# A change to a kernel

A Trainium2 kernel in raw Bass. Each change is traced through the code before it is run; then its result is given, and at the end why.

## The inputs

The reference program's inputs, by name, type and shape:

~~~text
x: float32 [4, 256, 256]
ctx_512: float32 [4, 256, 64]
mask_SxS2_bk1: bool [256, 256]
mask_BxS2_bf0: bool [4, 256]
g_xattn: float32 [2]
g_ffn: float32 [2]
L0_xattn_Wq: float32 [64, 64]
L0_xattn_Wk: float32 [64, 64]
L0_xattn_gamma_raw: float32 []
L0_ffn_gate_up_proj: float32 [4, 256, 512]
L0_ffn_down_proj: float32 [4, 256, 256]
L1_xattn_Wq: float32 [64, 64]
L1_xattn_bq: float32 [64]
L1_xattn_Wk: float32 [64, 64]
L1_xattn_bk: float32 [64]
L1_ffn_gate_w: float32 [256, 64]
L1_ffn_w_gate: float32 [64, 256, 96]
L1_ffn_w_up: float32 [64, 256, 96]
L1_ffn_w_down: float32 [64, 96, 256]
~~~

## The kernel

This version passes the check below. Parts that the changes do not touch are left out, as marked.

~~~python
from contextlib import ExitStack
import concourse.bass as bass
# ... lines 3 to 8 stand in the diff
EPS = 1e-5
TOP_K_RATIO = 0.3
HEADS0 = 4
TOP_K_EXPERTS = 8
MASKED = -1e35
# ... lines 14 to 19 stand in the diff
    C = ctx_in.shape[2]
    NT = B * S // P
    HB = S // P
    NE0, _, GU = gate_up.shape
    I0 = GU // 2
    KC = D // P
    IC = I0 // P
    T = B * S
    NE, _, I1 = w_gate.shape
    HALF = T // 2
    TOPK = max(1, int(S * TOP_K_RATIO))
    ROUNDS = -(-TOPK // 8)
    SIM_SCALE = 1.0 / (float(C // HEADS0) ** 0.5 * HEADS0)
    SCORE_SCALE = float(C) ** -0.5
# ... lines 34 to 40 stand in the diff
        def sem(name):
            return stack.enter_context(nc.semaphore(name))
        ident = sb("ident", [P, P])
        xs = sb("xs", [P, NT, D])
        ctx_rows = sb("ctx_rows", [P, NT, C])
        ctx_t = sb("ctx_t", [C, T])
        w_rows = sb("w_rows", [C, 4, C])
        w_t = sb("w_t", [C, 4, C])
        bias1 = sb("bias1", [C, 2])
        proj_t = sb("proj_t", [C, 4, T])
# ... lines 51 to 53 left out
        adj = sb("adj", [P, NT, S])
# ... lines 55 to 61 left out
        tg = sb("tg", [P, 4])
# ... lines 63 to 71 left out
        base = sb("base", [P, NT, D])
        xn = sb("xn", [P, NT, D])
        xn_t = sb("xn_t", [P, KC, T])
        gu_w = sb("gu_w", [P, NE0, KC, GU])
        down_w = sb("down_w", [P, NE0, IC, D])
        silu0 = sb("silu0", [P, 2, BANK])
        h0_t = sb("h0_t", [P, 2, IC, T // NE0])
        y0_t = sb("y0_t", [P, KC, T])
        row_max = sb("row_max", [P, NT])
        exp_bias = sb("exp_bias", [P, NT])
        row_sum = sb("row_sum", [P, NT])
        inv_sum = sb("inv_sum", [P, NT])
        live = sb("live", [P, NT])
        router = sb("router", [P, KC, NE])
        l_max = sb("l_max", [P, NT, 8])
        l_neg = sb("l_neg", [P, NT])
        e_top = sb("e_top", [P, NT, 8])
# ... lines 89 to 102 stand in the diff
        bank_filled = sem("bank_filled")
        act_evac, dve_evac = sem("act_evac"), sem("dve_evac")
        tanh_ready = sem("tanh_ready")
        coef_ready = sem("coef_ready")
        dve_step = sem("dve_step")
        pen_step, pen_ready = sem("pen_step"), sem("pen_ready")
        topk_ready, sig_ready, adj_ready = sem("topk_ready"), sem("sig_ready"), sem("adj_ready")
        base_ready = sem("base_ready")
        var_ready, eps_added, rstd_ready = sem("var_ready"), sem("eps_added"), sem("rstd_ready")
        ab_ready = sem("ab_ready")
        xn_ready = sem("xn_ready")
# ... lines 114 to 125 stand in the diff
            return len(fills) - 1
        F_CTX = [add_fill("ctx", "act"), add_fill("ctx", "dve")]
        F_W = add_fill("w", "dve")
        F_PROJ = [add_fill("proj", "act" if i % 2 else "dve") for i in range(4 * 2)]
        F_SIM = [add_fill("sim", "act" if i % 2 else "dve") for i in range(B)]
        F_SCORE = [add_fill("score", "act") for i in range(B)]
        F_ADJT = [add_fill("adjt", "dve") for i in range(B)]
        F_XNT = [add_fill("xnt", "act" if i % 2 else "dve") for i in range(B)]
        F_GU = []
        F_DOWN = []
        for e in range(NE0):
            F_GU.append((add_fill("gate", "act"), add_fill("up", "dve")))
            if e:
                F_DOWN.append(add_fill("down", "act"))
        F_DOWN.append(add_fill("down", "act"))
# ... lines 141 to 147 stand in the diff
            eng.wait_ge(act_evac if who == "act" else dve_evac, n)
        def bank(i):
            return psum[:, i % N_BANKS, :]
        def xn_t_view(k, b, permuted):
            if permuted:
                return xn_t[:, k].rearrange("p (e b g) -> p e b g", e=NE0, b=B)[:, :, b, :]
            return xn_t[:, k, b * S:(b + 1) * S]
# ... lines 155 to 160 stand in the diff
            sp.dma_start(ctx_rows[:], ctx_f).then_inc(ld["ctx"], 16)
            for i, w in enumerate((wq0, wk0, wq1, wk1)):
                sp.dma_start(w_rows[:, i, :], w).then_inc(ld["w"], 16)
            sp.dma_start(bias1[:, 0:1], bq1.rearrange("(c a) -> c a", a=1)).then_inc(ld["bias"], 16)
            sp.dma_start(bias1[:, 1:2], bk1.rearrange("(c a) -> c a", a=1)).then_inc(ld["bias"], 16)
            sp.dma_start(xs[:], x_f).then_inc(ld["x"], 16)
            sp.dma_start(gates[:, 0:2], g_xattn.rearrange("(a n) -> a n", a=1).to_broadcast([P, 2])).then_inc(ld["gates"], 16)
            sp.dma_start(gates[:, 2:4], g_ffn.rearrange("(a n) -> a n", a=1).to_broadcast([P, 2])).then_inc(ld["gates"], 16)
            sp.dma_start(gates[:, 4:5], gamma_raw.to_broadcast([P, 1])).then_inc(ld["gates"], 16)
            sp.dma_start(mask_s8[:], mask_ss.rearrange("(h p) m -> p h m", p=P)).then_inc(ld["ms"], 16)
            sp.dma_start(mask_b8[:].rearrange("p b s -> p (b s)"), mask_bs.rearrange("(a b) s -> a (b s)", a=1).to_broadcast([P, B * S])).then_inc(ld["mb"], 16)
            for e in range(NE0):
                sp.dma_start(gu_w[:, e], gate_up[e].rearrange("(k p) n -> p k n", p=P)).then_inc(ld["gu"], 16)
# ... lines 174 to 196 stand in the diff
        def _(pool):
            pool.memset(ident[:], 0.0).then_inc(ident_zero, 1)
            pool.wait_ge(ident_zero, 1)
            pool.affine_select(out=ident[:], in_=ident[:], compare_op=ALU.not_equal, fill=1.0, base=0,
# ... lines 201 to 206 stand in the diff
            pool.tensor_scalar(pen_b[:], mask_b8[:], MASKED, None, ALU.mult).then_inc(pen_step, 1)
            pool.wait_ge(pen_step, 3)
            def inverse_deviation(n):
                pool.wait_ge(var_ready, NT * (n + 1))
                pool.tensor_scalar(var_eps[:, n], mv[:, n, :, 1], EPS, None, ALU.add).then_inc(eps_added, 1)
                pool.wait_ge(eps_added, n + 1)
                pool.tensor_tensor(rstd[:, n], var_eps[:, n], minus_half[:], ALU.pow).then_inc(rstd_ready, 1)
            inverse_deviation(0)
            for b in range(B):
                for h in range(HB):
# ... lines 217 to 222 stand in the diff
                if i >= N_BANKS:
                    emptied(pe, i - N_BANKS)
            pe.wait_ge(ident_ready, 1)
            pe.wait_ge(ld["ctx"], 16)
            for half in range(2):
                i = F_CTX[half]
                begin(i)
                for t in range(NT // 2):
                    last = pe.transpose(bank(i)[0:C, t * P:(t + 1) * P], ctx_rows[:, half * (NT // 2) + t, :], ident[:])
                last.then_inc(bank_filled, 1)
            pe.wait_ge(ld["w"], 64)
            for i in range(4):
                last = pe.transpose(bank(F_W)[0:C, i * C:(i + 1) * C], w_rows[:, i, :], ident[0:C, 0:C])
            last.then_inc(bank_filled, 1)
# ... lines 237 to 239 left out
            for w in range(4):
                for half in range(2):
                    i = F_PROJ[w * 2 + half]
                    begin(i)
                    pe.matmul(bank(i)[0:C, :], w_t[:, w, :], ctx_t[:, half * HALF:(half + 1) * HALF],
                              start=True, stop=True).then_inc(bank_filled, 1)
            for layer, fill in ((0, F_SIM), (1, F_SCORE)):
                for n in range(4):
                    emptied(pe, F_PROJ[layer * 4 + n])
                for b in range(B):
                    i = fill[b]
                    begin(i)
                    for h in range(HB):
                        t = b * HB + h
                        last = pe.matmul(bank(i)[:, h * S:(h + 1) * S], proj_t[:, 2 * layer, t * P:(t + 1) * P],
                                         proj_t[:, 2 * layer + 1, b * S:(b + 1) * S], start=True, stop=True)
                    last.then_inc(bank_filled, 1)
            for b in range(B):
# ... lines 258 to 260 left out
                for h in range(HB):
                    for m in range(HB):
                        last = pe.transpose(bank(i)[:, h * S + m * P:h * S + (m + 1) * P],
                                            adj[:, b * HB + m, h * P:(h + 1) * P], ident[:])
                last.then_inc(bank_filled, 1)
            def transpose_normed(fill, ready):
                for b in range(B):
                    i = fill[b]
                    begin(i)
                    pe.wait_ge(xn_ready, ready + HB * (b + 1))
                    for k in range(KC):
                        for h in range(HB):
                            last = pe.transpose(bank(i)[:, k * S + h * P:k * S + (h + 1) * P],
                                                xn[:, b * HB + h, k * P:(k + 1) * P], ident[:])
                    last.then_inc(bank_filled, 1)
# ... lines 276 to 280 left out
            TE = T // NE0
            def expert_down0(e):
# ... lines 283 to 285 left out
                for hc in range(KC):
                    for ic in range(IC):
                        last = pe.matmul(bank(i)[:, hc * TE:(hc + 1) * TE], down_w[:, e, ic, hc * P:(hc + 1) * P],
                                         h0_t[:, e % 2, ic, :], start=ic == 0, stop=ic == IC - 1)
                last.then_inc(bank_filled, 1)
            for e in range(NE0):
                for part in range(2):
                    i = F_GU[e][part]
                    begin(i)
                    for ic in range(IC):
                        for k in range(KC):
                            c = part * I0 + ic * P
                            last = pe.matmul(bank(i)[:, ic * TE:(ic + 1) * TE], gu_w[:, e, k, c:c + P],
                                             xn_t[:, k, e * TE:(e + 1) * TE], start=k == 0, stop=k == KC - 1)
                    last.then_inc(bank_filled, 1)
# ... lines 301 to 305 left out
            for b in range(B):
                i = F_YT[b]
                begin(i)
                for h in range(HB):
                    for k in range(KC):
                        t = b * HB + h
                        last = pe.transpose(bank(i)[:, h * D + k * P:h * D + (k + 1) * P],
                                            y0_t[:, k, t * P:(t + 1) * P], ident[:])
                last.then_inc(bank_filled, 1)
            transpose_normed(F_XNT2, NT)
            pe.wait_ge(ld["router"], 16)
            for b in range(B):
                i = F_LOGIT[b]
                begin(i)
                for h in range(HB):
                    t = b * HB + h
                    for k in range(KC):
# ... lines 323 to 367 stand in the diff
            act.activation(tg[:], gates[:, 0:4], ACT.Tanh).then_inc(tanh_ready, 1)
            act.activation(gam[:], gates[:, 4:5], ACT.Sigmoid).then_inc(tanh_ready, 1)
            def filled(i):
                act.wait_ge(bank_filled, i + 1)
            filled(F_CTX[0])
            act.copy(ctx_t[:, 0:HALF], bank(F_CTX[0])[0:C, :]).then_inc(act_evac, 1)
            for n in (1, 3, 5, 7):
                w, half = n // 2, n % 2
                i = F_PROJ[n]
                filled(i)
                dst = proj_t[:, w, half * HALF:(half + 1) * HALF]
                if w < 2:
                    act.copy(dst, bank(i)[0:C, :]).then_inc(act_evac, 1)
                else:
                    act.wait_ge(ld["bias"], 32)
                    act.activation(dst, bank(i)[0:C, :], ACT.Identity, bias=bias1[:, w - 2:w - 1]).then_inc(act_evac, 1)
            for b in (1, 3):
                filled(F_SIM[b])
                act.mul(sim[:, b * HB:(b + 1) * HB, :].rearrange("p h s -> p (h s)"), bank(F_SIM[b]), SIM_SCALE).then_inc(act_evac, 1)
            for b in range(B):
                filled(F_SCORE[b])
                act.mul(scores[:, b * HB:(b + 1) * HB, :].rearrange("p h s -> p (h s)"), bank(F_SCORE[b]), SCORE_SCALE).then_inc(act_evac, 1)
            for b in range(B):
                emptied(act, F_SIM[b])
                act.activation(adj[:, b * HB:(b + 1) * HB, :], sim[:, b * HB:(b + 1) * HB, :], ACT.Sigmoid).then_inc(sig_ready, 1)
            act.wait_ge(ab_ready, 1)
            for t in range(NT):
                act.activation(base[:, t], xs[:, t], ACT.Identity, bias=a_shift[:, t:t + 1], scale=a_scale[:, t:t + 1]).then_inc(base_ready, 1)
            def evacuate_xnt(fill, permuted):
                for b in (1, 3):
                    filled(fill[b])
                    for k in range(KC):
                        last = act.copy(xn_t_view(k, b, permuted), xn_bank_view(fill[b], k, permuted))
                    last.then_inc(act_evac, 1)
            evacuate_xnt(F_XNT, True)
            def evacuate_down(e):
                filled(F_DOWN[e])
                for k in range(KC):
                    last = act.copy(y0_t[:, k].rearrange("p (n e) -> p e n", e=NE0)[:, e],
                                    bank(F_DOWN[e])[:, k * (T // NE0):(k + 1) * (T // NE0)])
                last.then_inc(act_evac, 1)
            for e in range(NE0):
# ... lines 410 to 412 left out
                act.activation(silu0[:, e % 2], bank(F_GU[e][0]), ACT.Silu).then_inc(act_evac, 1)
# ... lines 414 to 416 left out
            for t in range(NT):
                act.wait_ge(ebias_ready, t + 1)
                act.activation(work[:, t], work[:, t], ACT.Exp, bias=exp_bias[:, t:t + 1], scale=rstd[:, 2, t:t + 1],
                               accum_out=row_sum[:, t:t + 1]).then_inc(exp_ready, 1)
            evacuate_xnt(F_XNT2, False)
            for b in range(B):
                filled(F_LOGIT[b])
                act.copy(e_rest[:, b * HB:(b + 1) * HB].rearrange("p h n -> p (h n)"), bank(F_LOGIT[b])[:, 0:HB * NE]).then_inc(act_evac, 1)
# ... lines 425 to 438 stand in the diff
            def link(ins):
                steps[0] += 1
                ins.then_inc(dve_step, 1)
                dve.wait_ge(dve_step, steps[0])
            def filled(i):
                dve.wait_ge(bank_filled, i + 1)
            def statistics(n):
                for t in range(NT):
                    last = dve.bn_stats(stats[:, t], xs[:, t])
                link(last)
                for t in range(NT):
                    dve.bn_aggr(mv[:, n, t], stats[:, t]).then_inc(var_ready, 1)
            filled(F_CTX[1])
            dve.tensor_copy(ctx_t[:, HALF:T], bank(F_CTX[1])[0:C, :]).then_inc(dve_evac, 1)
            filled(F_W)
            dve.tensor_copy(w_t[:].rearrange("p w c -> p (w c)"), bank(F_W)[0:C, 0:4 * C]).then_inc(dve_evac, 1)
            for n in (0, 2, 4, 6):
                w, half = n // 2, n % 2
# ... lines 457 to 459 left out
                if w < 2:
                    dve.tensor_copy(dst, bank(i)[0:C, :]).then_inc(dve_evac, 1)
                else:
                    dve.wait_ge(ld["bias"], 32)
                    dve.tensor_scalar(dst, bank(i)[0:C, :], bias1[:, w - 2:w - 1], None, ALU.add).then_inc(dve_evac, 1)
            for b in (0, 2):
                filled(F_SIM[b])
                dve.tensor_scalar(sim[:, b * HB:(b + 1) * HB, :].rearrange("p h s -> p (h s)"), bank(F_SIM[b]), SIM_SCALE, None,
                                  ALU.mult).then_inc(dve_evac, 1)
# ... lines 469 to 478 left out
            dve.tensor_tensor(a_shift[:], a_shift[:], mv[:, 0, :, 0], ALU.mult).then_inc(ab_ready, 1)
            for t in range(NT):
# ... lines 481 to 488 left out
                dve.scalar_tensor_tensor(out=adj[:, t], in0=sim[:, t], scalar=kth, in1=adj[:, t], op0=ALU.is_ge,
                                         op1=ALU.mult).then_inc(adj_ready, 1)
            for b in range(B):
                two = slice(b * HB, (b + 1) * HB)
                filled(F_ADJT[b])
                dve.tensor_tensor(adj[:, two].rearrange("p h s -> p (h s)"), adj[:, two].rearrange("p h s -> p (h s)"),
                                  bank(F_ADJT[b]), ALU.add).then_inc(dve_evac, 1)
                emptied(dve, F_ADJT[b])
                dve.wait_ge(base_ready, HB * (b + 1))
                last = dve.scalar_tensor_tensor(out=xs[:, two], in0=adj[:, two], scalar=coef[:, 1:2], in1=base[:, two],
                                                op0=ALU.mult, op1=ALU.add)
            link(last)
            def normalise(n):
                dve.wait_ge(rstd_ready, n + 1)
                for t in range(NT):
                    dve.tensor_scalar(xn[:, t], xs[:, t], mv[:, n, t, 0:1], rstd[:, n, t:t + 1], ALU.subtract,
                                      ALU.mult).then_inc(xn_ready, 1)
            def evacuate_xnt(fill, permuted):
                for b in (0, 2):
                    filled(fill[b])
                    for k in range(KC):
                        last = dve.tensor_copy(xn_t_view(k, b, permuted), xn_bank_view(fill[b], k, permuted))
                    last.then_inc(dve_evac, 1)
# ... lines 512 to 515 left out
            for e in range(NE0):
                emptied(dve, F_GU[e][0])
                filled(F_GU[e][1])
                if e >= 2:
                    dve.wait_ge(bank_filled, F_DOWN[e - 2] + 1)
                dve.tensor_tensor(h0_t[:, e % 2].rearrange("p i t -> p (i t)"), silu0[:, e % 2], bank(F_GU[e][1]),
                                  ALU.mult).then_inc(dve_evac, 1)
                emptied(dve, F_GU[e][1])
                dve.sem_inc(h0_ready, 1)
            for b in range(B):
                two = slice(b * HB, (b + 1) * HB)
                filled(F_YT[b])
                last = dve.scalar_tensor_tensor(out=xs[:, two].rearrange("p h s -> p (h s)"), in0=bank(F_YT[b]),
                                                scalar=tg[:, 2:3], in1=xs[:, two].rearrange("p h s -> p (h s)"),
                                                op0=ALU.mult, op1=ALU.add).then_inc(dve_evac, 1)
# ... lines 531 to 536 left out
            for t in range(NT):
                link(dve.scalar_tensor_tensor(out=work[:, t], in0=xs[:, t], scalar=mv[:, 2, t, 0:1], in1=scores[:, t],
                                              op0=ALU.subtract, op1=ALU.mult))
                link(dve.tensor_tensor_reduce(out=work[:, t], in0=work[:, t], in1=pen[:, t], scale=1.0, scalar=2 * MASKED,
                                              op0=ALU.add, op1=ALU.max, accum_out=row_max[:, t:t + 1]))
                dve.scalar_tensor_tensor(out=exp_bias[:, t:t + 1], in0=row_max[:, t:t + 1], scalar=-1.0,
                                         in1=rstd[:, 2, t:t + 1], op0=ALU.mult, op1=ALU.mult).then_inc(ebias_ready, 1)
            link(dve.tensor_scalar(live[:], row_max[:], MASKED / 2, None, ALU.is_gt))
            dve.wait_ge(exp_ready, NT)
            link(dve.tensor_tensor(row_sum[:], row_sum[:], live[:], ALU.mult))
            link(dve.reciprocal(inv_sum[:], row_sum[:]))
            link(dve.scalar_tensor_tensor(out=inv_sum[:], in0=inv_sum[:], scalar=tg[:, 1:2], in1=live[:], op0=ALU.mult, op1=ALU.mult))
            for t in range(NT):
# ... lines 550 to 555 stand in the diff
            evacuate_xnt(F_XNT2, False)
            emptied(dve, F_LOGIT[B - 1])
            for t in range(NT):
                last = dve.max(l_max[:, t], e_rest[:, t])
            link(last)
            dve.tensor_scalar(l_neg[:], l_max[:, :, 0], -1.0, None, ALU.mult).then_inc(l_neg_ready, 1)
            for t in range(NT):
# ... lines 563 to 594 stand in the diff
def kernel(**inputs):
    import numpy as _np
    import concourse.bacc as _bacc
    from concourse import mybir as _mybir
    from concourse.bass_utils import run_bass_kernel_spmd as _run
    nc = _bacc.Bacc("TRN2", target_bir_lowering=False, num_devices=1)
    arrays, args = {}, []
    for name in _INS:
# ... lines 603 to 606 left out
        args.append(nc.dram_tensor(f"in_{name}", a.shape, _mybir.dt.from_np(a.dtype), kind="ExternalInput").ap())
# ... lines 608 to 612 left out
~~~

## The check

Each version is built for the chip and then run in the instruction-level simulator with its race detector on. The run must end, and the outputs must be finite and agree with the reference within bounds. A version can fail by a data race, a semaphore race, a deadlock, NaN or inf, wrong values, a read of memory that it has not written, or a refusal by the build. The simulator fills memory that was never written with NaN and refuses most reads of bytes that still belong to an earlier tile.

## Change 1, to the kernel above

~~~diff
--- before.py
+++ after.py
@@ -3,6 +3,9 @@
 from concourse import mybir
 F32 = mybir.dt.float32
 U8 = mybir.dt.uint8
+BF16 = mybir.dt.bfloat16
+I32 = mybir.dt.int32
+U32 = mybir.dt.uint32
 ALU = mybir.AluOpType
 ACT = mybir.ActivationFunctionType
 P = 128
@@ -14,6 +17,9 @@
 REMOVED = -3e38
 N_BANKS = 8
 BANK = 512
+LANES = 4
+PARTS = 3
+N_COLS = 2 + PARTS
 def gated_layers_kernel(nc, x, ctx_in, mask_ss, mask_bs, g_xattn, g_ffn, wq0, wk0, gamma_raw, gate_up, down,
                         wq1, bq1, wk1, bk1, router_w, w_gate, w_up, w_down, out):
     B, S, D = x.shape
@@ -34,7 +40,11 @@
     x_f = x.rearrange("b s d -> (b s) d").rearrange("(t p) d -> p t d", p=P)
     out_f = out.rearrange("b s d -> (b s) d").rearrange("(t p) d -> p t d", p=P)
     ctx_f = ctx_in.rearrange("b s d -> (b s) d").rearrange("(t p) d -> p t d", p=P)
-    rw_dram = nc.dram_tensor("routing_weights_t", [NE, T], F32, kind="Internal").ap()
+    MIN_QUADS = T * TOP_K_EXPERTS // P // LANES
+    MAX_QUADS = P // LANES
+    MAX_COUNT_TILES = T // P
+    xn_dram = nc.dram_tensor("normed_rows", [T + P, D], F32, kind="Internal").ap()
+    sums_dram = [nc.dram_tensor(f"expert_sums{n}", [T + P, D], F32, kind="Internal").ap() for n in range(2)]
     with ExitStack() as stack:
         def sb(name, shape, dt=F32):
             return stack.enter_context(nc.sbuf_tensor(name, shape, dt))
@@ -89,14 +99,41 @@
         e_val = sb("e_val", [P, NT, NE])
         e_rest = sb("e_rest", [P, NT, NE])
         rw = sb("rw", [P, NT, NE])
-        rw_t = sb("rw_t", [NE, T])
-        wg = sb("wg", [P, 2, KC, I1])
-        wu = sb("wu", [P, 2, KC, I1])
-        wd = sb("wd", [I1, 2, D])
-        rwb = sb("rwb", [I1, 2, T])
-        zeros = sb("zeros", [P, BANK])
-        silu1 = sb("silu1", [I1, 2, HALF])
-        h1_t = sb("h1_t", [I1, 2, T])
+        zeros = sb("zeros", [P, 2 * BANK])
+        chosen = sb("chosen", [P, NT, NE], BF16)
+        before = sb("before", [P, P], BF16)
+        ones_b = sb("ones_b", [P, P], BF16)
+        ones_f = sb("ones_f", [P, P])
+        rank = sb("rank", [P, NT, NE])
+        w_rest = sb("w_rest", [P, NT, NE])
+        w_parts = sb("w_parts", [P, NT, NE, PARTS], BF16)
+        n_tiles = sb("n_tiles", [P, NE])
+        n_tiles_i = sb("n_tiles_i", [P, 2, NE], I32)
+        tiles_end = sb("tiles_end", [P, NE])
+        list_scratch = sb("list_scratch", [P, 2, NE])
+        row_id = sb("row_id", [P, 1])
+        empty_row = sb("empty_row", [P, 1])
+        slot_id = sb("slot_id", [P, P], BF16)
+        tile_of = sb("tile_of", [P, 4])
+        tile_diag = sb("tile_diag", [P, 2, P])
+        first_rank = sb("first_rank", [P, P])
+        expert_of = sb("expert_of", [1, P], I32)
+        n_quads = sb("n_quads", [1, 4], I32)
+        local = sb("local", [P, 2, NT])
+        one_hot = sb("one_hot", [P, 2, NT, P], BF16)
+        cols = sb("cols", [P, 2, NT, N_COLS], BF16)
+        slot_cols = sb("slot_cols", [P, LANES, N_COLS])
+        slot_w = sb("slot_w", [P, LANES])
+        gather_at = sb("gather_at", [P, LANES], U32)
+        scatter_at = sb("scatter_at", [P, LANES], U32)
+        x_slots = sb("x_slots", [P, LANES, D])
+        x_slots_t = sb("x_slots_t", [P, 2, KC, P])
+        wg = sb("wg", [P, LANES, KC, I1])
+        wu = sb("wu", [P, LANES, KC, I1])
+        wd = sb("wd", [I1, LANES, D])
+        silu1 = sb("silu1", [I1, 2, P])
+        h1_t = sb("h1_t", [I1, 2, P])
+        y_slots = sb("y_slots", [P, LANES, D])
         psum = stack.enter_context(nc.psum_tensor("psum", [P, N_BANKS, BANK], F32))
         ld = {n: sem("ld_" + n) for n in ("x", "ctx", "w", "bias", "gates", "ms", "mb", "gu", "down", "router")}
         ident_zero, ident_ready = sem("ident_zero"), sem("ident_ready")
@@ -114,12 +151,17 @@
         silu0_ready, h0_ready = sem("silu0_ready"), sem("h0_ready")
         ebias_ready, exp_ready = sem("ebias_ready"), sem("exp_ready")
         l_neg_ready, e_ready, rw_ready = sem("l_neg_ready"), sem("e_ready"), sem("rw_ready")
-        rw_stored, x3_ready = sem("rw_stored"), sem("x3_ready")
-        w_landed = [sem("w_landed0"), sem("w_landed1")]
-        w_used, gu_filled, up_used = sem("w_used"), sem("gu_filled"), sem("up_used")
-        zeros_ready = sem("zeros_ready")
-        silu1_ready, h_ready = sem("silu1_ready"), sem("h_ready")
-        acc_done, out_ready, stored = sem("acc_done"), sem("out_ready"), sem("stored")
+        zeros_ready, consts_ready = sem("zeros_ready"), sem("consts_ready")
+        scratch_zeroed, x3_ready, x3_stored, xn_stored = sem("scratch_zeroed"), sem("x3_ready"), sem("x3_stored"), sem("xn_stored")
+        chosen_ready, diag_ready, lists_ready = sem("chosen_ready"), sem("diag_ready"), sem("lists_ready")
+        cols_ready, list_filled, list_copied, idx_ready = sem("cols_ready"), sem("list_filled"), sem("list_copied"), sem("idx_ready")
+        gathered = [sem(f"gathered{n}") for n in range(LANES)]
+        w_landed = [sem(f"w_landed{n}") for n in range(LANES)]
+        scattered = [sem(f"scattered{n}") for n in range(2)]
+        xt_filled, xt_copied, gu_filled = sem("xt_filled"), sem("xt_copied"), sem("gu_filled")
+        silu1_ready, h_ready, y_filled, y_ready = sem("silu1_ready"), sem("h_ready"), sem("y_filled"), sem("y_ready")
+        gathers_begun, scatters_begun = sem("gathers_begun"), sem("scatters_begun")
+        sums_loaded, out_ready, stored = sem("sums_loaded"), sem("out_ready"), sem("stored")
         fills = []
         def add_fill(name, engine):
             fills.append((name, engine))
@@ -141,7 +183,9 @@
         F_YT = [add_fill("yt", "dve") for i in range(B)]
         F_XNT2 = [add_fill("xnt2", "act" if i % 2 else "dve") for i in range(B)]
         F_LOGIT = [add_fill("logit", "act") for i in range(B)]
-        F_RWT = [add_fill("rwt", "act" if i % 2 else "dve") for i in range(2)]
+        F_RANK = add_fill("rank", "dve")
+        F_COUNT = add_fill("count", "dve")
+        F_TILES = add_fill("tiles", "dve")
         def emptied(eng, i):
             who = fills[i][1]
             n = sum(1 for f in fills[:i + 1] if f[1] == who)
@@ -155,6 +199,28 @@
         def xn_bank_view(i, k, permuted):
             src = bank(i)[:, k * S:(k + 1) * S]
             return src.rearrange("p (g e) -> p e g", e=NE0) if permuted else src
+        def need(eng, semaphore, n):
+            if not (isinstance(n, int) and n <= 0):
+                eng.wait_ge(semaphore, n)
+        class Tile:
+            def __init__(self, quad, lane):
+                self.quad, self.lane = quad, lane
+                self.j = quad * LANES + lane
+                self.two = lane % 2
+                self.pair = quad * 2 + lane // 2
+            def later(self, n):
+                return Tile(self.quad + (self.lane + n) // LANES, (self.lane + n) % LANES)
+        def over_tiles(eng, slot):
+            eng.wait_ge(lists_ready, 1)
+            inner_quads = eng.value_load(n_quads[0:1, 0:1], min_val=MIN_QUADS - 2, max_val=MAX_QUADS - 2)
+            for lane in range(LANES):
+                slot(Tile(0, lane), None)
+            with eng.Fori(1, inner_quads + 1) as quad:
+                for lane in range(LANES):
+                    slot(Tile(quad, lane), None)
+            for lane in range(LANES):
+                slot(Tile(inner_quads + 1, lane), LANES - 1 - lane)
+            return inner_quads + 1
         block = stack.enter_context(nc.Block())
         @block.sync
         def _(sp):
@@ -174,23 +240,28 @@
             for e in range(NE0):
                 sp.dma_start(down_w[:, e], down[e].rearrange("(k p) n -> p k n", p=P)).then_inc(ld["down"], 16)
             sp.dma_start(router[:], router_w.rearrange("(k p) n -> p k n", p=P)).then_inc(ld["router"], 16)
-            emptied(sp, F_RWT[0])
-            emptied(sp, F_RWT[1])
-            sp.dma_start(rw_dram, rw_t[:]).then_inc(rw_stored, 16)
-            sp.wait_ge(rw_stored, 16)
-            def load(e, k, used):
-                if used is not None:
-                    sp.wait_ge(w_used, used)
-                sp.dma_start(wg[:, k], w_gate[bass.ds(e, 1)].rearrange("a (k p) n -> p (a k) n", p=P)).then_inc(w_landed[k], 16)
-                sp.dma_start(wu[:, k], w_up[bass.ds(e, 1)].rearrange("a (k p) n -> p (a k) n", p=P)).then_inc(w_landed[k], 16)
-                sp.dma_start(wd[:, k], w_down[bass.ds(e, 1)].rearrange("a p n -> p (a n)")).then_inc(w_landed[k], 16)
-                sp.dma_start(rwb[:, k], rw_dram[bass.ds(e, 1), :].to_broadcast([I1, T])).then_inc(w_landed[k], 16)
-            load(0, 0, None)
-            load(1, 1, None)
-            with sp.Fori(1, NE // 2) as i:
-                load(2 * i, 0, 2 * i - 1)
-                load(2 * i + 1, 1, 2 * i)
-            sp.wait_ge(out_ready, NT // 2)
+            sp.wait_ge(zeros_ready, 1)
+            z_rows = zeros[:, 0:2 * BANK].rearrange("p (r d) -> p r d", d=D)
+            for n in range(NT // 4):
+                sp.dma_start(sums_dram[1][n * 4 * P:(n + 1) * 4 * P, :].rearrange("(p r) d -> p r d", p=P), z_rows).then_inc(scratch_zeroed, 16)
+            for rows in (sums_dram[0], sums_dram[1], xn_dram):
+                sp.dma_start(rows[T:T + P, :], zeros[:, 0:D]).then_inc(scratch_zeroed, 16)
+            sp.wait_ge(x3_ready, 1)
+            sp.dma_start(sums_dram[0][0:T, :].rearrange("(t p) d -> p t d", p=P), xs[:]).then_inc(x3_stored, 16)
+            sp.wait_ge(xn_ready, 2 * NT)
+            sp.dma_start(xn_dram[0:T, :].rearrange("(t p) d -> p t d", p=P), xn[:]).then_inc(xn_stored, 16)
+            def load_weights(tile, left):
+                need(sp, y_filled, tile.j - LANES + 1)
+                e = sp.value_load(expert_of[0:1, bass.ds(tile.j, 1)], min_val=0, max_val=NE - 1)
+                n = tile.lane
+                sp.dma_start(wg[:, n], w_gate[bass.ds(e, 1)].rearrange("a (p k) n -> p (a k) n", p=P)).then_inc(w_landed[n], 16)
+                sp.dma_start(wu[:, n], w_up[bass.ds(e, 1)].rearrange("a (p k) n -> p (a k) n", p=P)).then_inc(w_landed[n], 16)
+                sp.dma_start(wd[:, n], w_down[bass.ds(e, 1)].rearrange("a p n -> p (a n)")).then_inc(w_landed[n], 16)
+            last_quad = over_tiles(sp, load_weights)
+            for n in range(2):
+                sp.wait_ge(scattered[n], last_quad * 32 + 32)
+                sp.dma_start((base, adj)[n][:], sums_dram[n][0:T, :].rearrange("(t p) d -> p t d", p=P)).then_inc(sums_loaded, 16)
+            sp.wait_ge(out_ready, 1)
             sp.dma_start(out_f, xs[:]).then_inc(stored, 16)
             sp.wait_ge(stored, 16)
         @block.gpsimd
@@ -201,6 +272,16 @@
                                pattern=[[-1, P]], channel_multiplier=1).then_inc(ident_ready, 1)
             pool.memset(zeros[:], 0.0).then_inc(zeros_ready, 1)
             pool.memset(minus_half[:], -0.5).then_inc(pen_step, 1)
+            pool.memset(ones_b[:], 1.0).then_inc(consts_ready, 1)
+            pool.memset(ones_f[:], 1.0).then_inc(consts_ready, 1)
+            pool.iota(row_id[:], [[0, 1]], base=0, channel_multiplier=1, allow_small_or_imprecise_dtypes=True).then_inc(consts_ready, 1)
+            pool.iota(empty_row[:], [[0, 1]], base=T, channel_multiplier=1, allow_small_or_imprecise_dtypes=True).then_inc(consts_ready, 1)
+            pool.iota(slot_id[:], [[1, P]], base=0, channel_multiplier=0, allow_small_or_imprecise_dtypes=True).then_inc(consts_ready, 1)
+            for n in range(2):
+                pool.iota(cols[:, n, :, 1], [[P, NT]], base=-T, channel_multiplier=0, allow_small_or_imprecise_dtypes=True).then_inc(consts_ready, 1)
+            pool.wait_ge(consts_ready, 7)
+            pool.affine_select(out=before[:], in_=ones_b[:], compare_op=ALU.is_gt, fill=0.0, base=0,
+                               pattern=[[1, P]], channel_multiplier=-1).then_inc(consts_ready, 1)
             pool.wait_ge(ld["ms"], 16)
             pool.tensor_scalar(pen_s[:], mask_s8[:], MASKED, None, ALU.mult).then_inc(pen_step, 1)
             pool.wait_ge(ld["mb"], 16)
@@ -217,6 +298,28 @@
                     pool.tensor_tensor(pen[:, b * HB + h], pen_s[:, h], pen_b[:, b], ALU.add).then_inc(pen_ready, 1)
             for n in range(1, 4):
                 inverse_deviation(n)
+            pool.wait_ge(scratch_zeroed, 16 * (NT // 4 + 3))
+            pool.wait_ge(x3_stored, 16)
+            pool.wait_ge(xn_stored, 16)
+            def gather(tile):
+                need(pool, xt_filled, tile.j - LANES + 1)
+                pool.wait_ge(idx_ready, tile.j + 1)
+                pool.sem_inc(gathers_begun, 1)
+                pool.indirect_dma_start(x_slots[:, tile.lane, :], None, xn_dram,
+                                        bass.IndirectOffsetOnAxis(ap=gather_at[:, tile.lane:tile.lane + 1], axis=0)).then_inc(gathered[tile.lane], 16)
+            def scatter(tile):
+                pool.wait_ge(y_ready, tile.j + 1)
+                need(pool, scattered[tile.two], tile.pair * 16)
+                pool.sem_inc(scatters_begun, 1)
+                pool.indirect_dma_start(sums_dram[tile.two], bass.IndirectOffsetOnAxis(ap=scatter_at[:, tile.lane:tile.lane + 1], axis=0),
+                                        y_slots[:, tile.lane, :], None, compute_op=ALU.add).then_inc(scattered[tile.two], 16)
+            def slot(tile, left):
+                if left is None or left >= 3:
+                    gather(tile.later(3))
+                scatter(tile)
+            for n in range(3):
+                gather(Tile(0, n))
+            over_tiles(pool, slot)
         @block.tensor
         def _(pe):
             def begin(i):
@@ -323,45 +426,63 @@
                         last = pe.matmul(bank(i)[:, h * NE:(h + 1) * NE], xn_t[:, k, t * P:(t + 1) * P], router[:, k, :],
                                          start=k == 0, stop=k == KC - 1)
                 last.then_inc(bank_filled, 1)
-            for half in range(2):
-                i = F_RWT[half]
-                begin(i)
-                pe.wait_ge(rw_ready, (half + 1) * NT // 2)
-                for t in range(NT // 2):
-                    last = pe.transpose(bank(i)[0:NE, t * P:(t + 1) * P], rw[:, half * NT // 2 + t, :], ident[:])
-                last.then_inc(bank_filled, 1)
-            emptied(pe, F_RWT[0])
-            emptied(pe, F_RWT[1])
+            pe.wait_ge(chosen_ready, 1)
+            pe.wait_ge(consts_ready, 8)
+            begin(F_RANK)
+            rank_ps = bank(F_RANK).rearrange("p (t e) -> p t e", t=NT)
+            pe.matmul(rank_ps, before[:], chosen[:], start=True, stop=False)
+            for t in range(NT - 1):
+                last = pe.matmul(rank_ps[:, t + 1:NT, :], ones_b[:], chosen[:, t:t + 1, :].to_broadcast([P, NT - 1 - t, NE]),
+                                 start=False, stop=t == NT - 2)
+            last.then_inc(bank_filled, 1)
+            begin(F_COUNT)
+            for t in range(NT):
+                last = pe.matmul(bank(F_COUNT)[:, 0:NE], ones_b[:], chosen[:, t, :], start=t == 0, stop=t == NT - 1)
+            last.then_inc(bank_filled, 1)
+            begin(F_TILES)
+            pe.wait_ge(diag_ready, 1)
+            pe.matmul(bank(F_TILES)[:, 0:2 * P], ones_f[:], tile_diag[:].rearrange("p n j -> p (n j)"), start=True, stop=True).then_inc(bank_filled, 1)
+            emptied(pe, F_TILES)
             emptied(pe, F_LOGIT[B - 1])
-            pe.wait_ge(zeros_ready, 1)
-            for n in range(4):
-                pe.matmul(psum[:, 4 + n, :], zeros[:, 0:P], zeros[:], start=True, stop=False, skip_group_check=True)
-            def gate_up1(e, k, pair, first=False):
-                pe.wait_ge(w_landed[k], 64 * pair + 64)
-                for half in range(2):
-                    if not first:
-                        pe.wait_ge(up_used, 2 * e + half - 1)
-                    for part, w in enumerate((wg, wu)):
-                        for c in range(KC):
-                            last = pe.matmul(psum[0:I1, 2 * half + part, :], w[:, k, c, :],
-                                             xn_t[:, c, half * HALF:(half + 1) * HALF],
-                                             start=c == 0, stop=c == KC - 1)
-                    last.then_inc(gu_filled, 1)
-            def down1(e, k, signal=None):
-                pe.wait_ge(h_ready, 2 * e + 2)
+            def slot_lists(tile):
+                pe.wait_ge(cols_ready, tile.j + 1)
+                need(pe, list_copied, tile.j - 1)
                 for t in range(NT):
-                    last = pe.matmul(psum[:, 4 + t // 2, (t % 2) * D:(t % 2 + 1) * D], h1_t[:, k, t * P:(t + 1) * P],
-                                     wd[:, k, :], start=False, stop=signal is not None, skip_group_check=True)
-                last.then_inc(signal or w_used, 1)
-            gate_up1(0, 0, 0, first=True)
-            gate_up1(1, 1, 0)
-            down1(0, 0)
-            with pe.Fori(1, NE // 2) as i:
-                gate_up1(2 * i, 0, i)
-                down1(2 * i - 1, 1)
-                gate_up1(2 * i + 1, 1, i)
-                down1(2 * i, 0)
-            down1(NE - 1, 1, acc_done)
+                    last = pe.matmul(psum[:, tile.two, 0:N_COLS], one_hot[:, tile.two, t, :], cols[:, tile.two, t, :],
+                                     start=t == 0, stop=t == NT - 1)
+                last.then_inc(list_filled, 1)
+            def transpose_slots(tile):
+                pe.wait_ge(gathered[tile.lane], tile.quad * 16 + 16)
+                need(pe, xt_copied, tile.j - 1)
+                for k in range(KC):
+                    last = pe.transpose(psum[:, 2 + tile.two, k * P:(k + 1) * P],
+                                        x_slots[:, tile.lane, :].rearrange("p (n k) -> p k n", k=KC)[:, k, :], ident[:])
+                last.then_inc(xt_filled, 1)
+            def gate_up1(tile):
+                pe.wait_ge(xt_copied, tile.j + 1)
+                pe.wait_ge(w_landed[tile.lane], tile.quad * 48 + 48)
+                need(pe, h_ready, tile.j - 1)
+                for part, w in enumerate((wg, wu)):
+                    for k in range(KC):
+                        last = pe.matmul(psum[0:I1, 4 + tile.two, part * P:(part + 1) * P], w[:, tile.lane, k, :],
+                                         x_slots_t[:, tile.two, k, :], start=k == 0, stop=k == KC - 1)
+                last.then_inc(gu_filled, 1)
+            def down1(tile):
+                pe.wait_ge(h_ready, tile.j + 1)
+                need(pe, y_ready, tile.j - 1)
+                pe.matmul(psum[:, 6 + tile.two, 0:D], h1_t[:, tile.two, :], wd[:, tile.lane, :],
+                          start=True, stop=True).then_inc(y_filled, 1)
+            def slot(tile, left):
+                gate_up1(tile)
+                if left is None or left >= 3:
+                    slot_lists(tile.later(3))
+                if left is None or left >= 1:
+                    transpose_slots(tile.later(1))
+                down1(tile)
+            for n in range(3):
+                slot_lists(Tile(0, n))
+            transpose_slots(Tile(0, 0))
+            over_tiles(pe, slot)
         @block.scalar
         def _(act):
             act.wait_ge(ld["gates"], 48)
@@ -425,14 +546,30 @@
             for t in range(NT):
                 act.wait_ge(l_neg_ready, 1)
                 act.activation(e_val[:, t], e_rest[:, t], ACT.Exp, bias=l_neg[:, t:t + 1]).then_inc(e_ready, 1)
-            filled(F_RWT[1])
-            act.copy(rw_t[:, HALF:T], bank(F_RWT[1])[0:NE, :]).then_inc(act_evac, 1)
-            def silu_halves(e):
-                for half in range(2):
-                    act.wait_ge(gu_filled, 2 * e + half + 1)
-                    act.activation(silu1[:, half], psum[0:I1, 2 * half, :], ACT.Silu).then_inc(silu1_ready, 1)
-            with act.Fori(0, NE) as e:
-                silu_halves(e)
+            def copy_lists(tile):
+                need(act, idx_ready, tile.j - LANES + 1)
+                act.wait_ge(list_filled, tile.j + 1)
+                act.copy(slot_cols[:, tile.lane, :], psum[:, tile.two, 0:N_COLS]).then_inc(list_copied, 1)
+            def copy_slots_t(tile):
+                need(act, gu_filled, tile.j - 1)
+                act.wait_ge(xt_filled, tile.j + 1)
+                act.copy(x_slots_t[:, tile.two].rearrange("p k n -> p (k n)"), psum[:, 2 + tile.two, 0:D]).then_inc(xt_copied, 1)
+            def slot(tile, left):
+                act.wait_ge(gu_filled, tile.j + 1)
+                need(act, h_ready, tile.j - 1)
+                act.activation(silu1[:, tile.two], psum[0:I1, 4 + tile.two, 0:P], ACT.Silu).then_inc(silu1_ready, 1)
+                if left is None or left >= 3:
+                    copy_lists(tile.later(3))
+                if left is None or left >= 1:
+                    copy_slots_t(tile.later(1))
+                act.wait_ge(y_filled, tile.j + 1)
+                need(act, scattered[tile.two], (tile.pair - 1) * 16)
+                act.activation(y_slots[:, tile.lane, :], psum[:, 6 + tile.two, 0:D], ACT.Copy,
+                               scale=slot_w[:, tile.lane:tile.lane + 1]).then_inc(y_ready, 1)
+            for n in range(3):
+                copy_lists(Tile(0, n))
+            copy_slots_t(Tile(0, 0))
+            over_tiles(act, slot)
         @block.vector
         def _(dve):
             steps = [0]
@@ -550,6 +687,7 @@
                 last = dve.scalar_tensor_tensor(out=xs[:, t], in0=work[:, t], scalar=inv_sum[:, t:t + 1], in1=xs[:, t],
                                                 op0=ALU.mult, op1=ALU.add)
             link(last)
+            dve.sem_inc(x3_ready, 1)
             statistics(3)
             dve.wait_ge(var_ready, 4 * NT)
             normalise(3)
@@ -563,32 +701,88 @@
                 dve.wait_ge(e_ready, t + 1)
                 link(dve.max(e_top[:, t], e_val[:, t]))
                 link(dve.match_replace(e_rest[:, t], e_top[:, t], e_val[:, t], -1.0))
+                dve.tensor_scalar(chosen[:, t], e_rest[:, t], 0.0, None, ALU.is_lt)
                 link(dve.scalar_tensor_tensor(out=e_rest[:, t], in0=e_rest[:, t], scalar=0.0, in1=e_val[:, t], op0=ALU.is_lt,
                                               op1=ALU.mult, accum_out=l_neg[:, t:t + 1]))
                 link(dve.reciprocal(l_max[:, t, 0:1], l_neg[:, t:t + 1]))
-                dve.tensor_scalar(rw[:, t], e_rest[:, t], l_max[:, t, 0:1], None, ALU.mult).then_inc(rw_ready, 1)
-            filled(F_RWT[0])
-            dve.tensor_copy(rw_t[:, 0:HALF], bank(F_RWT[0])[0:NE, :]).then_inc(dve_evac, 1)
-            def weigh(e, k, pair, first):
-                dve.wait_ge(w_landed[k], 64 * pair + 64)
-                if not first:
-                    dve.wait_ge(w_used, e - 1)
-                for half in range(2):
-                    dve.wait_ge(silu1_ready, 2 * e + half + 1)
-                    cols = slice(half * HALF, (half + 1) * HALF)
-                    dve.tensor_tensor(h1_t[:, k, cols], silu1[:, half], psum[0:I1, 2 * half + 1, :], ALU.mult).then_inc(up_used, 1)
-                    dve.wait_ge(up_used, 2 * e + half + 1)
-                    dve.tensor_tensor(h1_t[:, k, cols], h1_t[:, k, cols], rwb[:, k, cols], ALU.mult).then_inc(h_ready, 1)
-            weigh(0, 0, 0, True)
-            weigh(1, 1, 0, True)
-            with dve.Fori(1, NE // 2) as i:
-                weigh(2 * i, 0, i, False)
-                weigh(2 * i + 1, 1, i, False)
-            dve.wait_ge(acc_done, 1)
-            for n in range(NT // 2):
-                two = xs[:, 2 * n:2 * n + 2].rearrange("p h s -> p (h s)")
-                dve.scalar_tensor_tensor(out=two, in0=psum[:, 4 + n, :], scalar=tg[:, 3:4], in1=two, op0=ALU.mult,
-                                         op1=ALU.add).then_inc(out_ready, 1)
+                link(dve.tensor_scalar(rw[:, t], e_rest[:, t], l_max[:, t, 0:1], tg[:, 3:4], ALU.mult, ALU.mult))
+            dve.sem_inc(chosen_ready, 1)
+            link(dve.tensor_copy(w_parts[:, :, :, 0], rw[:]))
+            link(dve.tensor_tensor(w_rest[:], rw[:], w_parts[:, :, :, 0], ALU.subtract))
+            link(dve.tensor_copy(w_parts[:, :, :, 1], w_rest[:]))
+            link(dve.tensor_tensor(w_rest[:], w_rest[:], w_parts[:, :, :, 1], ALU.subtract))
+            link(dve.tensor_copy(w_parts[:, :, :, 2], w_rest[:]))
+            filled(F_RANK)
+            link(dve.scalar_tensor_tensor(out=rank[:].rearrange("p t e -> p (t e)"), in0=bank(F_RANK), scalar=1.0,
+                                          in1=chosen[:].rearrange("p t e -> p (t e)"), op0=ALU.add, op1=ALU.mult))
+            dve.tensor_scalar(rank[:], rank[:], -1.0, None, ALU.add).then_inc(dve_evac, 1)
+            filled(F_COUNT)
+            dve.tensor_scalar(n_tiles_i[:, 0], bank(F_COUNT)[:, 0:NE], float(P - 1), None, ALU.add).then_inc(dve_evac, 1)
+            emptied(dve, F_COUNT)
+            link(dve.tensor_scalar(n_tiles_i[:, 1], n_tiles_i[:, 0], 7, None, ALU.arith_shift_right))
+            link(dve.tensor_copy(n_tiles[:], n_tiles_i[:, 1]))
+            link(dve.memset(list_scratch[:], 0.0))
+            link(dve.tensor_tensor_scan(tiles_end[:], n_tiles[:], list_scratch[:, 0], 0.0, ALU.add, ALU.add))
+            dve.wait_ge(consts_ready, 8)
+            link(dve.tensor_scalar(list_scratch[:, 0], tiles_end[:], row_id[:], 0.0, ALU.is_le, ALU.add, accum_out=tile_of[:, 0:1]))
+            link(dve.scalar_tensor_tensor(out=list_scratch[:, 1], in0=tiles_end[:], scalar=row_id[:], in1=n_tiles[:],
+                                          op0=ALU.is_le, op1=ALU.mult, accum_out=tile_of[:, 1:2]))
+            link(dve.tensor_tensor(tile_of[:, 1:2], row_id[:], tile_of[:, 1:2], ALU.subtract))
+            link(dve.tensor_scalar(tile_of[:, 2:3], tile_of[:, 0:1], float(NE), float(MAX_COUNT_TILES), ALU.is_ge, ALU.mult))
+            link(dve.tensor_tensor(tile_of[:, 1:2], tile_of[:, 1:2], tile_of[:, 2:3], ALU.add))
+            link(dve.tensor_scalar(tile_of[:, 0:1], tile_of[:, 0:1], float(NE - 1), None, ALU.min))
+            link(dve.tensor_scalar(tile_of[:, 1:2], tile_of[:, 1:2], float(P), None, ALU.mult))
+            for n in range(2):
+                last = dve.tensor_scalar(tile_diag[:, n], ident[:], tile_of[:, n:n + 1], None, ALU.mult)
+            last.then_inc(diag_ready, 1)
+            link(dve.tensor_scalar(n_tiles_i[0:1, 0, 0:1], tiles_end[0:1, NE - 1:NE], float(LANES - 1), None, ALU.add))
+            link(dve.tensor_scalar(n_tiles_i[0:1, 1, 0:1], n_tiles_i[0:1, 0, 0:1], 2, None, ALU.arith_shift_right))
+            link(dve.tensor_scalar(n_quads[0:1, 0:1], n_tiles_i[0:1, 1, 0:1], 2.0, None, ALU.subtract))
+            filled(F_TILES)
+            dve.tensor_copy(first_rank[:], bank(F_TILES)[:, P:2 * P])
+            dve.tensor_copy(expert_of[:], bank(F_TILES)[0:1, 0:P]).then_inc(dve_evac, 1)
+            emptied(dve, F_TILES)
+            dve.sem_inc(lists_ready, 1)
+            def prepare(tile):
+                need(dve, list_filled, tile.j - 1)
+                two = tile.two
+                e = dve.value_load(expert_of[0:1, bass.ds(tile.j, 1)], min_val=0, max_val=NE - 1)
+                link(dve.tensor_tensor(local[:, two], rank[:, :, bass.ds(e, 1)].rearrange("p t a -> p (t a)"),
+                                       first_rank[:, bass.ds(tile.j, 1)].to_broadcast([P, NT]), ALU.subtract))
+                dve.tensor_scalar(cols[:, two, :, 0], local[:, two], -1.0, row_id[:], ALU.mult, ALU.add)
+                dve.tensor_copy(cols[:, two, :, 2:N_COLS], w_parts[:, :, bass.ds(e, 1), :].rearrange("p t a n -> p t (a n)"))
+                for t in range(NT):
+                    last = dve.tensor_scalar(one_hot[:, two, t, :], slot_id[:], local[:, two, t:t + 1], None, ALU.is_equal)
+                last.then_inc(cols_ready, 1)
+            def slot_rows(tile):
+                n = tile.lane
+                dve.wait_ge(list_copied, tile.j + 1)
+                need(dve, y_ready, tile.j - LANES + 1)
+                need(dve, gathered[n], tile.quad * 16)
+                dve.scalar_tensor_tensor(out=slot_w[:, n:n + 1], in0=slot_cols[:, n, 2:3], scalar=slot_cols[:, n, 3:4],
+                                         in1=slot_cols[:, n, 4:5], op0=ALU.add, op1=ALU.add)
+                dve.scalar_tensor_tensor(out=gather_at[:, n:n + 1], in0=slot_cols[:, n, 0:1], scalar=empty_row[:],
+                                         in1=slot_cols[:, n, 1:2], op0=ALU.add, op1=ALU.add).then_inc(idx_ready, 1)
+            def slot(tile, left):
+                n = tile.lane
+                need(dve, scattered[tile.two], (tile.pair - 1) * 16)
+                dve.tensor_copy(scatter_at[:, n:n + 1], gather_at[:, n:n + 1])
+                dve.wait_ge(silu1_ready, tile.j + 1)
+                need(dve, y_filled, tile.j - 1)
+                dve.tensor_tensor(h1_t[:, tile.two], silu1[:, tile.two], psum[0:I1, 4 + tile.two, P:2 * P], ALU.mult).then_inc(h_ready, 1)
+                if left is None or left >= 3:
+                    slot_rows(tile.later(3))
+                if left is None:
+                    prepare(tile.later(4))
+            prepare(Tile(0, 0))
+            prepare(Tile(0, 1))
+            for n in range(3):
+                slot_rows(Tile(0, n))
+                if n < 2:
+                    prepare(Tile(0, n + 2))
+            over_tiles(dve, slot)
+            dve.wait_ge(sums_loaded, 32)
+            dve.tensor_tensor(xs[:], base[:], adj[:], ALU.add).then_inc(out_ready, 1)
 _INS = ["x", "ctx_512", "mask_SxS2_bk1", "mask_BxS2_bf0", "g_xattn", "g_ffn", "L0_xattn_Wq", "L0_xattn_Wk",
         "L0_xattn_gamma_raw", "L0_ffn_gate_up_proj", "L0_ffn_down_proj", "L1_xattn_Wq", "L1_xattn_bq", "L1_xattn_Wk",
         "L1_xattn_bk", "L1_ffn_gate_w", "L1_ffn_w_gate", "L1_ffn_w_up", "L1_ffn_w_down"]
~~~

### Trace

1. Hunks in order.
   - Dtypes and `LANES = 4`, `PARTS = 3`, `N_COLS = 5`.
   - DRAM scratch `xn_dram` and `sums_dram[0..1]`, each with T+P rows.
   - SBUF: expert lists, one-hots and slot buffers. `rw_t`, `rwb` and the half-T `h1_t` go.
   - New semaphores, and fills `F_RANK`, `F_COUNT`, `F_TILES` in place of `F_RWT`.
   - `need`, `Tile` and `over_tiles` (a runtime loop over quads).
   - SP: scratch stores, indexed weight loads, final loads into `base` and `adj`.
   - Pool: constants, gathers, accumulating scatters.
   - PE: rank, count and tile matmuls, then per-tile work in banks 0 to 7.
   - ACT: list copy, transpose copy, silu, scaled y.
   - DVE: chosen, ranks, lists, `prepare`, `slot_rows`, `slot`, final add.

2. Shapes. A 512-wide bank holding `HB * S`, `KC * S` and `NT * NE` is consistent with S = D = 256, T = 1024, NT = 8, KC = 2, NE = 64. `MIN_QUADS` = 16 and `MAX_QUADS` = 32. The inner loop makes 14 to 30 trips, and j ends at 63 to 127. `expert_of` and `first_rank` have 128 columns, so they fit. `zeros` has 1024 columns, viewed as 4 rows of 256. Removed `rwb` (8192 B), `h1_t`, `rw_t` and `silu1` offset most of the additions, so the space growth is small.

3. Scratch. `scratch_zeroed` receives 2 + 3 DMAs = 80, and Pool waits 16·(8//4+3) = 80. `x3_ready` follows `link(last)`. `xn_ready` of 16 is two normalisations, matching `transpose_normed(F_XNT2, NT)`. Pool waits on both stores before any gather, so no row is read before it is written.

4. List arithmetic. `before[p, m]` is 1 for m > p, so the first rank matmul counts earlier rows, and the ones matmuls add earlier row tiles. `(rank+1)*chosen-1` gives -1 for rows not chosen. A matched slot has columns p - slot and 128t - 1024; adding `empty_row` = 1024 + slot gives 128t + p. Both columns are exact in bf16 where matched. An empty slot gives 1024 + slot, a unique dump row. The Trainium skill's DMA page asks for unique scatter indices within one DMA, and this holds, since one tile serves one expert. Tiles past the last get first rank of at least 8·128 and match nothing. The values come out right.

5. Constants. Two memsets, three iotas and two more iotas make 7; `affine_select` makes 8. PE and DVE wait for 8 before reading `before` and `row_id`. This closes.

6. PSUM. `emptied(pe, F_TILES)` and `emptied(pe, F_LOGIT[B - 1])` free all fill banks. Lists use banks 0/1 and wait `list_copied` ≥ j-1. Transposes use 2/3 behind `xt_copied` ≥ j-1. Gate/up use 4/5 behind `h_ready` ≥ j-1. Down uses 6/7 behind `y_ready` ≥ j-1. At j = 6, for example, `h_ready` ≥ 5 means tile 4, the previous user of bank 4, is finished. DVE reads the up half only after `silu1_ready`, so ACT has left that bank. No collision is seen.

7. DMA slots. `gather` at j = 8 waits `xt_filled` ≥ 5, so tile 4 has left lane 0. `load_weights` waits `y_filled` ≥ 5, so tile 4's down is done. Each scatter waits `scattered[two]` ≥ pair·16, so accumulates into one buffer never overlap. Final wait: two scatters per quad and buffer give 32·(last_quad+1), which equals `last_quad * 32 + 32`. `gathers_begun` and `scatters_begun` have no waiter and do no harm.

8. Deadlock? Prologue: DVE prepares 0 and 1. PE fills lists 0 and 1, and ACT copies them. DVE runs `slot_rows(0)`, then `prepare(2)` needing `list_filled` ≥ 1. In a middle slot j, PE's `slot_lists(j+3)` needs the `prepare(j+3)` from DVE slot j-1, which needs `list_filled` for tile j+1. That was filled in PE slot j-2. DVE's `slot_rows(j+3)` needs ACT's list copy, which stands before y(j). No cycle appears.

9. Is `gather_at` ordered before DVE's own `scatter_at` copy in the last quad, where no `prepare` runs? `slot_rows(L3)` runs in slot L0 and the copy in slot L3. In between, slot L2 waits for silu(L2). ACT issues that after y(L1), which needs down(L1), which needs `h_ready` of L1, an instruction behind `slot_rows(L3)` in DVE's FIFO. The chain closes it.

10. Does `prepare` order its own write of `local` before its reads? The lines are `link(dve.tensor_tensor(local[:, two], ...))`, then `dve.tensor_scalar(cols[:, two, :, 0], local[:, two], -1.0, row_id[:], ...)`, then eight `one_hot` instructions with `local[:, two, t:t + 1]` as pointer scalar. The only guard is `link`: `steps[0] += 1`, `ins.then_inc(dve_step, 1)`, `dve.wait_ge(dve_step, steps[0])`. `steps[0]` is a Python integer, fixed while the code is being built.

11. Running it, with K links before the tile section: the prologue's four `prepare` calls wait for K+1 to K+4. Quad 0 issues `prepare` for j = 4 to 7, waiting K+5 to K+8. The `Fori` body is traced once, so its four waits are constants K+9 to K+12. On trip 1 the semaphore enters at K+8 and each wait is exact. On trip 2 it enters at K+12, and its first `local` write would make it K+13. The wait asks only for K+9, already met, so it holds nothing. Trips 3 to 14 or more are the same.

12. Does another wait cover it? Inside `prepare`, `need(dve, list_filled, ...)` and `value_load` stand before the `local` write. Nothing but the stale wait stands between that write and the `cols` read. The Trainium skill's VectorE page states that the DRAIN does not make a same-engine read-after-write safe, and that without a semaphore between two consecutive ops a tail or a `[P,1]` operand is read stale. The removed `weigh` used `dve.wait_ge(up_used, 2 * e + half + 1)`, whose value moved with the loop; `link` has no such term.

13. Other `link` calls stand outside the runtime loop and stay exact. The `h1_t` path now has one multiply and needs no self wait. The final add waits `sums_loaded` ≥ 32, and `base` and `adj` have had their last readers.

14. Ranking: the fault of steps 10 to 12 is met on every schedule, since at least 14 inner trips run and trip 2 already has an unordered write and read of `local` in SBUF. The race detector should report it. Wrong one-hots or columns would be only a later consequence. Lesser doubts, such as builder acceptance of the rank group's partial-region accumulation, rest on unseen checks. The forecast is a data race on `local`.

Verdict before the run: it fails with a data race (chance of passing: 9 in 100).

### Result

The version failed with a data race.

~~~text
RaceCondition: Single-core race (core 0)
READ(local) without proper synchronization with prior op WRITE(local) which is DVE instruction #580, but this READ is only synchronized with DVE instructions through #575.
Prior Instruction I-2697 : DVE TensorTensor out=[dt.float32@local_set:[[16, 128], [1, 8]]] in=[dt.float32@rank_set:R[DVE_tmp_2700][[512, 128], [64, 8]], dt.float32@first_rank_set:R[DVE_tmp_2702][[128, 128], [0, 8]]] op=AluOpType.subtract  update:S[dve_step]++1
Current Instruction I-2705 : DVE TensorScalarPtr wait:S[dve_step]>=253 out=[dt.bfloat16@cols_set:[[80, 128], [5, 8]]] in=[dt.float32@local_set:[[16, 128], [1, 8]], -1, dt.float32@row_id_set:[[1, 128], [1, 1]]] op0=AluOpType.mult reverse0=False op1=AluOpType.add reverse1=False apply_transpose=False is_tensor_scalar_addr=False is_scalar_tensor_tensor=False is_tensor_tensor_scan=False negate_second_output=False 
~~~

## Trying a fix

Steps 10 to 12 found this: I-2697 is the linked write of `local`, DVE #580, and I-2705 is the `cols` read behind `dve_step` >= 253, a build-time constant. A repair needs a loop-carried count for that one write.

~~~diff
--- before.py
+++ after.py
@@ -163,4 +163,5 @@
         gathers_begun, scatters_begun = sem("gathers_begun"), sem("scatters_begun")
         sums_loaded, out_ready, stored = sem("sums_loaded"), sem("out_ready"), sem("stored")
+        local_ready = sem("local_ready")
         fills = []
         def add_fill(name, engine):
@@ -748,6 +749,7 @@
                 two = tile.two
                 e = dve.value_load(expert_of[0:1, bass.ds(tile.j, 1)], min_val=0, max_val=NE - 1)
-                link(dve.tensor_tensor(local[:, two], rank[:, :, bass.ds(e, 1)].rearrange("p t a -> p (t a)"),
-                                       first_rank[:, bass.ds(tile.j, 1)].to_broadcast([P, NT]), ALU.subtract))
+                dve.tensor_tensor(local[:, two], rank[:, :, bass.ds(e, 1)].rearrange("p t a -> p (t a)"),
+                                  first_rank[:, bass.ds(tile.j, 1)].to_broadcast([P, NT]), ALU.subtract).then_inc(local_ready, 1)
+                dve.wait_ge(local_ready, tile.j + 1)
                 dve.tensor_scalar(cols[:, two, :, 0], local[:, two], -1.0, row_id[:], ALU.mult, ALU.add)
                 dve.tensor_copy(cols[:, two, :, 2:N_COLS], w_parts[:, :, bass.ds(e, 1), :].rearrange("p t a n -> p t (a n)"))
~~~

`prepare` runs once per tile in order of `j`, so its write raises `local_ready` to exactly `tile.j + 1`, and the wait moves with the quad. The last quad calls no `prepare`, so no count is missing. The patch adds one semaphore and no memory; `link` stays exact outside the loop. The remaining risk is a second fault in the gather, scatter or weight waits that the first stop hid, but their counts recount cleanly. Chance of passing: 87 in 100.

The patched version passed the check.

The run confirms the repair for this check; the patched version was not run on a chip. The patch cures the fault: the write of `local` now carries its own count, and the wait moves with `tile.j`. The order is the one that `link` was meant to give, so no overlap and no part of the change is given up. `prepare` holds the only `link` call inside the runtime loop, so no other place needs mending.

## Why change 1 failed

The deciding rule is that a read after a write on the Vector engine needs a semaphore wait or an explicit drain that holds on every trip. The message applies it, and the Trainium skill's VectorE page agrees: without one, the tail of a just-written tile reads stale on trn2. `local` is new with the change, so nothing guarded it before. A chip would be at risk too (not run).

The trace in hindsight. The verdict before the run was right. Steps 10 to 12 decided it, and they hold. The printed wait is likely one of the loop's constants K+9 to K+12; which trip and lane failed is not printed.

Two steps are false in a detail. Step 1 says "`rw_t`, `rwb` and the half-T `h1_t` go"; the diff resizes `h1_t` from `[I1, 2, T]` to `[I1, 2, P]` and does not remove it, and its old rows were T wide, not half of T. Step 2 repeats this by listing `h1_t` and `silu1` as removed; `silu1` too is only resized, from `[I1, 2, HALF]` to `[I1, 2, P]`. Nothing in the verdict rests on either.

Step 14's doubt about builder acceptance of the rank group rested on unseen checks; the patched version keeps that group and passed, which settles it for this check. The deadlock, index and DMA-slot questions of steps 4, 7 and 8 are likewise settled there.

To carry over. When a helper that counts its waits in a Python variable is called inside a runtime loop such as `Fori`, run the second trip with the semaphore's real value: the value it asks for must keep pace with the semaphore, by the loop index, a count carried in the loop or a reset on each trip. If it does not, it no longer orders the write and read on the same engine, and another wait or an explicit drain between them must.
